# A change to a kernel

A Trainium2 kernel in raw Bass. Each change is traced through the code before it is run; then its result is given, and at the end why.

## The inputs

From the reference program:

~~~python
kernel_name = 'mk_gnn_preln_d2_gnn_r8_896af3'
_drawn_inputs = setup_inputs
def setup_inputs(seed: int=0):
    np.random.seed(seed)
    _w = jnp.asarray
    def _rec_inputs():
        import jax
        import jax.numpy as jnp
        _gk = jax.random.key(seed)
        x = -8.776e-05 + 1 * jax.random.normal(jax.random.fold_in(_gk, 1), (1250, 512), jnp.float32)
        _s = jax.random.randint(jax.random.fold_in(_gk, 2), (20000,), 0, 1250, jnp.int32)
        _d = jax.random.randint(jax.random.fold_in(_gk, 3), (20000,), 0, 1250, jnp.int32)
        _loop = jnp.arange(1250, dtype=jnp.int32)
        src = jnp.concatenate([_s, _d, _loop])
        dst = jnp.concatenate([_d, _s, _loop])
        _o = jnp.argsort(dst, stable=True)
        src = src[_o]
        dst = dst[_o]
        edge_weight = jax.random.uniform(jax.random.fold_in(_gk, 13), (41250,), jnp.float32, 0.0, 0.999998)
        return (x, src, dst, edge_weight)
    x, src, dst, edge_weight = _rec_inputs()
    def _L0_gnn_setup():
        import jax, jax.numpy as jnp
        import numpy as np
        N_NODES = 1250
        N_EDGES = 20000
        D_FEAT = 512
        OUT_CH = 512
        key = jax.random.key(seed)
        k1, k2, k3, k4 = jax.random.split(key, 4)
        x = jax.random.normal(k1, (N_NODES, D_FEAT), dtype=jnp.float32)
        edge_index = jax.random.randint(k2, (N_EDGES, 2), 0, N_NODES, dtype=jnp.int64)
        W = jax.random.normal(k3, (OUT_CH, 2 * D_FEAT), dtype=jnp.float32) / np.sqrt(2 * D_FEAT)
        b = jax.random.normal(k4, (OUT_CH,), dtype=jnp.float32) * 0.01
        return {'x': x, 'edge_index': edge_index, 'num_local_nodes': N_NODES, 'W': W, 'b': b}
    _L0_gnn_all = _L0_gnn_setup()
    _L0_gnn_in = {k: v for k, v in _L0_gnn_all.items() if k in ('W', 'b')}
    del _L0_gnn_all
    def _L1_gnn_setup():
        import jax, jax.numpy as jnp
        import numpy as np
        N_NODES = 12500
        N_EDGES = 50000
        IN_FT = 512
        OUT_FT = 512
        key = jax.random.key(seed)
        k_feat, k_ei, k_ew, k_w, k_a = jax.random.split(key, 5)
        feat = jax.random.normal(k_feat, (N_NODES, IN_FT), dtype=jnp.float32)
        edge_index = jax.random.randint(k_ei, (2, N_EDGES), 0, N_NODES, dtype=jnp.int64)
        edge_weight = jax.random.uniform(k_ew, (N_EDGES,), dtype=jnp.float32)
        bound = float(np.sqrt(6.0 / (IN_FT + OUT_FT)))
        W = jax.random.uniform(k_w, (OUT_FT, IN_FT), dtype=jnp.float32, minval=-bound, maxval=bound)
        alpha = jnp.array(0.25, dtype=jnp.float32)
        return {'feat': feat, 'edge_index': edge_index, 'edge_weight': edge_weight, 'num_nodes': N_NODES, 'W': W, 'alpha': alpha}
    _L1_gnn_all = _L1_gnn_setup()
    _L1_gnn_in = {k: v for k, v in _L1_gnn_all.items() if k in ('W', 'alpha')}
    del _L1_gnn_all
    return {'x': x, 'src': src, 'dst': dst, 'edge_weight': edge_weight, 'L0_gnn_W': _L0_gnn_in['W'], 'L0_gnn_b': _L0_gnn_in['b'], 'L1_gnn_W': _L1_gnn_in['W'], 'L1_gnn_alpha': _L1_gnn_in['alpha']}
def setup_inputs(seed=0):
    import zlib
    import numpy as np
    out = dict(_drawn_inputs(seed))
    spreads = {}
    factors = {'L0_gnn_b': 3.811}
    for name, (base, spread) in spreads.items():
        noise = np.random.default_rng([zlib.crc32(name.encode()), seed]).standard_normal(out[name].shape)
        drawn = base * np.exp(spread * noise) if base else spread * noise
        out[name] = jnp.asarray(drawn.astype(out[name].dtype))
    for name, factor in factors.items():
        out[name] = (out[name] * factor).astype(out[name].dtype)
    return out
~~~

## The kernel

This version passes the check below. Parts that the changes do not touch are left out, as marked.

~~~python
from contextlib import ExitStack
import concourse.bass as bass
from concourse import mybir
ALU = mybir.AluOpType
ACT = mybir.ActivationFunctionType
AX = mybir.AxisListType
F32 = mybir.dt.float32
F32R = mybir.dt.float32r
BF16 = mybir.dt.bfloat16
F16 = mybir.dt.float16
I32 = mybir.dt.int32
U16 = mybir.dt.uint16
# ... lines 13 to 17 left out
NBLK = N // BN
NBKT = NBLK * NBLK
EROWS = 125
ECOLS = E // EROWS
# ... lines 22 to 24 left out
PAIR = 2
# ... lines 26 to 31 left out
NT = MIXC + PURE
AGRP = MGRP + NGRP
# ... lines 34 to 41 left out
RING = 6
CHUNK = 66
NCHUNK = ECOLS // CHUNK
# ... lines 45 to 50 stand in the diff
FIRST = [sum(at < k for at, _ in PE_COLS) for k in range(NCHUNK + 1)]
ACT_BEFORE = [sum(KINDS[k][c] == "A" for k, c in PE_COLS[:q]) for q in range(len(PE_COLS))]
DVE_BEFORE = [sum(KINDS[k][c] == "V" for k, c in PE_COLS[:q]) for q in range(len(PE_COLS))]
# ... lines 54 to 56 left out
SPLIT = (slice(0, 112), slice(112, BN))
X_PARTS = (slice(0, 2), slice(2, NBLK))
BASES_AT, PREFIX_AT, PICK_AT, SLOTS_AT = 4, 9, 14, 30
COUNT_BACK, COPY_BACK = 7, 1
# ... lines 61 to 66 left out
KC = D // P
# ... lines 68 to 74 left out
def build(nc, x, src, dst, edge_weight, w0, b0, w1, alpha, out):
    rows_dram = nc.dram_tensor("edge_rows", [2, AGRP, GRP * P], BF16).ap()
    table_dram = nc.dram_tensor("edge_table", [1 + P * NT, TABLE_FIELDS], F32).ap()
    with ExitStack() as top:
        def sb(name, shape, dt, scope=top, side="left"):
            return scope.enter_context(nc.sbuf_tensor(name, shape, dt, side=side))
        def sem(name):
            return top.enter_context(nc.semaphore(name))
        S = sb("S", [P, NBLK, D], F32)
        ident = sb("ident", [P, P], F32)
# ... lines 85 to 95 left out
        with ExitStack() as digits:
            dig_s = sb("dig_s", [EROWS, NBLK, ECOLS], BF16, digits)
            dig_d = sb("dig_d", [EROWS, NBLK, ECOLS], BF16, digits)
# ... lines 99 to 105 left out
        with ExitStack() as early:
            w_in = sb("w_in", [P, KC, 2 * D], F32, early, "right")
            zeros = sb("zeros", [P, NT, TABLE_FIELDS], F32, early, "right")
            def early_sb(name, shape, dt):
                return sb(name, shape, dt, early, "right")
            ones = early_sb("ones", [P, P], F32)
            before = early_sb("before", [P, P], F32)
# ... lines 113 to 116 left out
            spread_sum = early_sb("spread_sum", [HCOLS * NBLK, NBLK, NBLK], F32)
            zt = early_sb("zt", [EROWS, NBKT], F32)
            tiles_of = early_sb("tiles_of", [EROWS, NBKT], F32)
            tiles_to = early_sb("tiles_to", [EROWS, NBKT], F32)
            tile_base = early_sb("tile_base", [EROWS, NBKT], F32)
            slot_base = early_sb("slot_base", [EROWS, NBKT], F32)
            both = early_sb("both", [EROWS, NMIX], F32)
# ... lines 124 to 132 stand in the diff
        scope_ab = ExitStack()
        a_hi = sb("a_hi", [BN, NBLK * D], F32R, scope_ab, "right")
        a_lo = sb("a_lo", [BN, NBLK * D], F32R, scope_ab, "right")
        b_hi = sb("b_hi", [BN, NBLK * D], F32R, scope_ab, "right")
        b_lo = sb("b_lo", [BN, NBLK * D], F32R, scope_ab, "right")
        with ExitStack() as scope:
            def sb1(name, shape, dt, where=scope):
                return sb(name, shape, dt, where)
# ... lines 141 to 153 left out
            with ExitStack() as ranks:
                hot = sb1("hot", [EROWS + 3, NBKT, CHUNK], BF16, ranks)
# ... lines 156 to 162 left out
            hot_room = sb1("hot_room", [P, NBKT * CHUNK], BF16)
            weight_all = raw[:, :, W_AT]
            iota = sb1("iota", [P, NT + 1], F32)
# ... lines 166 to 175 stand in the diff
            lane = sb1("lane", [EROWS, 2, CHUNK], F32)
            row_no = sb1("row_no", [EROWS, ECOLS], I32)
            mix_no = sb1("mix_no", [EROWS, ECOLS], F32)
            in_mix = sb1("in_mix", [EROWS, CHUNK], BF16)
            bkt_small = sb1("bkt_small", [NBKT, 8], F32)
            w0T = [sb1(f"w0T_{part}", [P, 2 * KC, D], F32R) for part in ("hi", "lo")]
# ... lines 182 to 184 left out
            h1T = [sb1(f"h1T_{part}", [P, KC, BN + 1], F32R) for part in ("hi", "lo")]
            sums = sb1("sums", [BN, 3, NBLK], F32)
            psum = scope.enter_context(nc.psum_tensor("psum1", [P, 8, 512], F32))
            code_ps = psum[:, 0, 0:NT]
            weight_ps = psum[:, 1, 0:NT]
# ... lines 190 to 198 stand in the diff
            dst_in = sem("dst_in")
            weight_in = sem("weight_in")
            x_in = [sem(f"x_in{part}") for part in range(2)]
            w_loaded = sem("w_loaded")
            small_in = sem("small_in")
            consts = sem("consts")
# ... lines 205 to 223 left out
            counted = sem("counted")
            count_out = sem("count_out")
# ... lines 226 to 230 left out
            upper_in = sem("upper_in")
            slot_bases = sem("slot_bases")
# ... lines 233 to 239 stand in the diff
            act_pieces = sem("act_pieces")
            dve_pieces = sem("dve_pieces")
# ... lines 242 to 263 left out
            with nc.Block() as block:
                @block.sync
                def _(sp):
                    for rows in SPLIT:
                        sp.dma_start(src_i[rows], src.rearrange("(p c) -> p c", p=EROWS)[rows]).then_inc(src_in, 16)
                    for part, blocks in enumerate(X_PARTS):
                        for rows in SPLIT:
                            sp.dma_start(S[rows, blocks], x.rearrange("(b p) d -> p b d", p=BN)[rows, blocks]).then_inc(x_in[part], 16)
                        if part == 0:
                            sp.dma_start(w_in[:], w0.rearrange("(o p) i -> p o i", p=P)).then_inc(w_loaded, 16)
                    sp.dma_start(bias_row[:], b0.rearrange("(a d) -> a d", a=1)).then_inc(small_in, 16)
                    sp.dma_start(alpha_t[:], alpha.rearrange("(a d) -> a d", a=1).to_broadcast([P, 1])).then_inc(small_in, 16)
                    sp.wait_ge(cleared, 1)
                    sp.dma_start(table_dram[1:1 + P * NT].rearrange("(p t) f -> p (t f)", p=P),
                                 zeros.rearrange("p t f -> p (t f)")).then_inc(cleared_dram, 16)
# ... lines 279 to 286 stand in the diff
                                         base_up.rearrange("s d c -> s (d c)")).then_inc(upper_in, 16)
                    for k in range(2):
                        sp.wait_ge(scattered[k], 16 * SENT[k])
                    sp.wait_ge(slots_ready, NCHUNK)
                    sp.dma_start(raw.rearrange("p t f -> p (t f)"),
                                 table_dram[1:1 + P * NT].rearrange("(p t) f -> p (t f)", p=P)).then_inc(table_in, 16)
                    sp.wait_ge(table_in, 16)
                    sp.wait_ge(small_in, 32)
                @block.gpsimd
                def _(pool):
                    steps = [0]
                    def own(ins):
                        steps[0] += 1
                        ins.then_inc(pool_own, 1)
                        pool.wait_ge(pool_own, steps[0])
                    pool.iota(iota[:], [[1, NT + 1]], base=0, channel_multiplier=0,
                              allow_small_or_imprecise_dtypes=True).then_inc(consts, 1)
                    own(pool.memset(ones[:], 1.0))
                    pool.affine_select(out=ident[:], in_=ones[:], compare_op=ALU.is_equal, fill=0.0, base=0,
                                       pattern=[[-1, P]], channel_multiplier=1).then_inc(consts, 1)
                    own(pool.affine_select(out=before[:], in_=ones[:], compare_op=ALU.is_gt, fill=0.0, base=0,
                                           pattern=[[1, P]], channel_multiplier=-1))
# ... lines 309 to 314 stand in the diff
                                  allow_small_or_imprecise_dtypes=True))
                    pool.iota(minus_no[:], [[0, 1]], base=-1, channel_multiplier=-1,
                              allow_small_or_imprecise_dtypes=True).then_inc(consts, 1)
                    pool.tensor_copy(ones_r[:], ones[0:2, :]).then_inc(ones_row_r, 1)
                    own(pool.memset(all_one, 1.0))
                    own(pool.tensor_scalar(t1, n_bkt, -(NBLK - 1) / 2, 1.0 / NBLK, ALU.add, ALU.mult))
# ... lines 321 to 325 left out
                    pool.tensor_scalar(dst_coef, src_start, -float(NBLK), 1.0, ALU.mult, ALU.add).then_inc(table_coef, 1)
# ... lines 327 to 353 left out
                def _(dve):
                    steps = [0]
                    def own(ins):
                        steps[0] += 1
                        ins.then_inc(vstep, 1)
                        dve.wait_ge(vstep, steps[0])
                    def hot_of_block(k, s):
                        cols = slice(k * CHUNK, (k + 1) * CHUNK)
                        dve.tensor_tensor(hot[0:EROWS, s * NBLK:(s + 1) * NBLK, :], dig_d[:, :, cols],
                                          dig_s[:, s, cols].unsqueeze(1).to_broadcast([EROWS, NBLK, CHUNK]),
                                          ALU.mult).then_inc(hot_made, 1)
                    def bases(k):
                        dve.wait_ge(count_out, k + 1)
                        if k > 0:
                            dve.wait_ge(carried, k)
                        dve.tensor_tensor_scan(counts.rearrange("s d c -> s (d c)"), keep.rearrange("s d c -> s (d c)"),
# ... lines 370 to 376 stand in the diff
                        dve.tensor_tensor(base_lo[:], counts[:, :, 0:CHUNK], base_hi[:], ALU.subtract).then_inc(base_rows, 1)
                        dve.wait_ge(base_rows, 2 * k + 2)
                        dve.tensor_copy(counts[:, :, 0], counts[:, :, CHUNK]).then_inc(carried, 1)
                    def pick(k, g):
# ... lines 381 to 390 stand in the diff
                    def slots(k):
                        cols = slice(k * CHUNK, (k + 1) * CHUNK)
                        quotient, upper, whole, after = (planes[:, i, :] for i in range(4))
                        tile, at = tile_no[:, k % 2, :], lane[:, k % 2, :]
                        dve.wait_ge(picked, (k + 1) * NPICK)
                        own(dve.tensor_reduce(slot[:], planes.rearrange("p b c -> p c b"), AX.X, ALU.add))
# ... lines 397 to 408 left out
                    def column(q):
# ... lines 410 to 418 left out
                        else:
                            shape = [EROWS, PIECES, TILE]
                            dve.scalar_tensor_tensor(out=lane_piece[r][:], in0=iota[0:EROWS, 0:TILE].unsqueeze(1).to_broadcast(shape),
                                                     scalar=lane[:, k % 2, at:at + 1],
                                                     in1=fields[:, c, PIECE_AT:PIECE_AT + PIECES].unsqueeze(2).to_broadcast(shape),
                                                     op0=ALU.is_equal, op1=ALU.mult).then_inc(dve_pieces, 1)
# ... lines 425 to 437 left out
                    for f, digit in enumerate((dig_s, dig_d)):
                        for v in range(NBLK):
                            dve.tensor_scalar(digit[:, v, :], blk[:, f, :], float(v), None, ALU.is_equal).then_inc(digits_ready, 1)
                    dve.wait_ge(consts, 2)
# ... lines 442 to 447 stand in the diff
                    pair_of = blk_a[:, 1, :]
                    own(dve.tensor_scalar(pair_of, blk[:, 1, :], -0.5, 0.5, ALU.add, ALU.mult))
                    own(dve.tensor_scalar(pair_of, pair_of, MAGIC, 1.0 - MAGIC, ALU.add, ALU.add))
                    dve.scalar_tensor_tensor(out=mix_no[:], in0=blk[:, 0, :], scalar=float(NBP), in1=pair_of, op0=ALU.mult, op1=ALU.add)
# ... lines 452 to 454 left out
                    own(dve.tensor_tensor(masked[:], hist_ps.rearrange("p (d c) -> p d c", d=NBLK),
                                          same_col[:].unsqueeze(1).to_broadcast(shape), ALU.mult))
                    own(dve.tensor_reduce(by_col[:], masked[:], AX.X, ALU.add))
                    shape = [HCOLS * NBLK, NBLK, NBLK]
                    dve.tensor_tensor(spread_sum[:], same_blk[:].unsqueeze(2).to_broadcast(shape),
# ... lines 460 to 466 stand in the diff
                    dve.tensor_scalar(zt_p[:, :, 0], total_p[:, :, 0], -(TILE - 1) / 2, 1.0 / TILE, ALU.add, ALU.mult)
                    own(dve.tensor_reduce(both[:], total_p, AX.X, ALU.add))
                    own(dve.tensor_scalar(zt_p[:, :, 1], both[:], (TILE - 1) / 2 - TILE, 1.0 / TILE, ALU.add, ALU.mult))
# ... lines 470 to 481 left out
                    own(dve.scalar_tensor_tensor(out=start, in0=pair_b, scalar=float(PAIR), in1=first_of_blk,
                                                 op0=ALU.mult, op1=ALU.subtract))
                    by_blk = tile_base.rearrange("p (s d) -> p s d", s=NBLK)
                    dve.tensor_tensor(by_blk, zt.rearrange("p (s d) -> p s d", s=NBLK),
                                      start.unsqueeze(2).to_broadcast([EROWS, NBLK, NBLK]), ALU.add).then_inc(base_ready, 1)
                    dve.wait_ge(base_ready, 1)
                    dve.tensor_scalar(slot_p[:, :, 0], base_p[:, :, 0], float(TILE), None, ALU.mult)
# ... lines 489 to 501 stand in the diff
                    upper_bits = local[:, 0, :]
                    own(dve.scalar_tensor_tensor(out=upper_bits, in0=node_f[:, 0, :], scalar=float(TILE), in1=node_f[:, 1, :],
                                                 op0=ALU.mult, op1=ALU.add))
                    own(dve.scalar_tensor_tensor(out=upper_bits, in0=blk[:, 0, :], scalar=-float(BN * TILE), in1=upper_bits,
                                                 op0=ALU.mult, op1=ALU.add))
# ... lines 507 to 510 left out
                    dve.tensor_scalar(fields[:].bitcast(I32)[:, :, CODE_AT], upper_bits, float(SHIFT_S * TILE + 1) - UPPER,
                                      65536.0, ALU.add, ALU.mult).then_inc(code_ready, 1)
# ... lines 513 to 520 left out
                    for k in range(NCHUNK):
                        for i in range(FIRST[k + 1] - FIRST[k]):
                            q = FIRST[k] + i
                            column(q)
                            if k == 0 and i == 1:
# ... lines 526 to 528 left out
                                dve.tensor_tensor(shift[0:BN, :], neg_mean[0:BN, :], rstd[0:BN, :], ALU.mult).then_inc(rstd_ready, 1)
                            b, stage = divmod(q - REST_AT, STEP)
                            if stage == 0 and 0 <= b < NBLK:
                                low_of_h(b)
# ... lines 533 to 540 stand in the diff
                                    if i == PICK_AT + g // 2 * 2:
                                        pick(k + 1, g)
                                if i == SLOTS_AT:
# ... lines 544 to 559 left out
                    own(dve.scalar_tensor_tensor(out=local_d[:, 0:MIXC], in0=odd[:], scalar=1.0, in1=local_d[:, 0:MIXC],
                                                 op0=ALU.add, op1=ALU.mult))
                    dve.tensor_scalar(local_o[:], local_d[:, 0:MIXC], -1.0, None, ALU.mult)
                @block.tensor
                def _(pe):
                    def count(k, cols):
                        for c in cols:
# ... lines 567 to 574 stand in the diff
                        n = k * NPICK + g
# ... lines 576 to 582 stand in the diff
                        pe.matmul(psum[0:EROWS, 3 + n % 3, 0:nb * CHUNK], before_b[0:EROWS + 3, 0:EROWS],
                                  hot[:, g * PICK:g * PICK + nb, :].rearrange("p b c -> p (b c)"),
                                  start=True, stop=True).then_inc(prefixed, 1)
                    def place(q):
# ... lines 587 to 592 left out
                        for f in range(PIECES):
                            mm = pe.matmul(code_ps if f == 0 else weight_ps, lane_piece[r][:, f, :], hot_tile[r][:],
                                           start=(q == 0 and f < 2), stop=True, skip_group_check=True)
                        mm.then_inc(placed, 1)
                    def turn_w(i):
                        if i >= 2:
                            pe.wait_ge(w_lo, i - 1)
                        for o in range(KC):
                            mm = pe.matmul(psum[:, 6 + i % 2, o * P:(o + 1) * P], w_in[:, o, i * P:(i + 1) * P], ident[:],
                                           start=(o == 0), stop=(o == KC - 1), skip_group_check=True)
                        mm.then_inc(w_ps, 1)
# ... lines 604 to 612 left out
                    def turn_h(b):
# ... lines 614 to 616 left out
                        for c in range(KC):
                            mm = pe.transpose(turn_ps[:, c, :], h1[:, c * P:(c + 1) * P], ident[0:BN, 0:BN])
                        mm.then_inc(h_ps, 1)
                    def product(b, m, c):
# ... lines 621 to 633 left out
                        mm = pe.matmul(ps, h1T[1][:, c, 0:BN], w0T[0][:, m * KC + c, :], start=False, stop=(c == KC - 1))
                        if c == KC - 1:
                            mm.then_inc(ab_ps, 1)
# ... lines 637 to 643 left out
                    for g in range(ECOLS // HCOLS):
                        cols = slice(g * HCOLS, (g + 1) * HCOLS)
                        mm = pe.matmul(hist_ps, by_group[:, g].rearrange("p s c -> p (s c)"), dig_d[:, :, cols],
                                       start=(g == 0), stop=(g == ECOLS // HCOLS - 1))
                    mm.then_inc(hist_done, 1)
# ... lines 649 to 664 left out
                    pe.wait_ge(count_out, 2)
                    for k in range(NCHUNK):
                        last = FIRST[k + 1] - FIRST[k] - 1
                        for i in range(last + 1):
# ... lines 669 to 679 left out
                            part = i - last + COUNT_BACK
# ... lines 681 to 685 left out
                            elif i == 6:
# ... lines 687 to 689 left out
                                pe.matmul(psum[0:1, 4, 0:PURE], all_one, started[:], start=True, stop=True)
                                pe.matmul(psum[0:1, 5, 0:PURE // PAIR], src_start, started[:, 0:PURE:PAIR],
                                          start=True, stop=True).then_inc(tables_ps, 1)
                @block.scalar
                def _(act):
                    def copy_counts(k):
# ... lines 696 to 709 stand in the diff
                            return
                        r = q % RING
                        c = k * CHUNK + at
                        act.wait_ge(col_hot, ACT_BEFORE[q] + 1)
                        for f in range(PIECES):
                            ins = act.activation(lane_piece[r][:, f, :], hot_lane[r][:], ACT.Copy,
                                                 scale=fields[:, c, PIECE_AT + f:PIECE_AT + f + 1])
                        ins.then_inc(act_pieces, 1)
# ... lines 718 to 720 left out
                    def out_of_psum(b, m, part, done):
                        act.copy((a_hi, b_hi, a_lo, b_lo)[2 * part + m][:, b * D:(b + 1) * D],
                                 psum[0:BN, AB_BANK[m], :]).then_inc(done, 1)
# ... lines 724 to 726 left out
                    act.wait_ge(consts, 3)
                    act.copy(ident_b[:], ident[:])
                    act.copy(before_b[:], before[:]).then_inc(act_own, 1)
                    act.mul(minus_ident[:], ident[:], -1.0).then_inc(act_own, 1)
                    for v in range(NBLK):
                        act.wait_ge(digits_ready, v + 1)
                        ins = act.copy(by_group[:, :, v, :], dig_s[:, v, :].rearrange("p (g c) -> p g c", c=HCOLS))
                    ins.then_inc(grouped, 1)
                    steps = [2]
                    def step(ins):
                        steps[0] += 1
                        ins.then_inc(act_own, 1)
# ... lines 739 to 747 left out
                    def turned_weights(pair):
                        for i in (2 * pair, 2 * pair + 1):
                            act.wait_ge(w_ps, i + 1)
                            act.copy(w0T[0][:, i, :], psum[:, 6 + i % 2, :]).then_inc(w_hi, 1)
                        for i in (2 * pair, 2 * pair + 1):
                            act.wait_ge(w_low, i + 1)
                            act.copy(w0T[1][:, i, :], psum[:, 6 + i % 2, :]).then_inc(w_lo, 1)
                    act.wait_ge(act_own, 2)
                    act.wait_ge(x_in[0], 32)
                    moments(range(2))
                    copy_counts(0)
                    turned_weights(0)
                    act.wait_ge(mix_bases, 1)
                    act.activation(base_up.rearrange("s (q k) c -> s q (k c)", k=2),
                                   mix_at[:].unsqueeze(2).to_broadcast([NBLK, NBP, 2 * CHUNK]), ACT.Copy,
                                   bias=-float(MID_TILE) * UPPER, scale=UPPER).then_inc(upper_row, 1)
# ... lines 764 to 773 left out
                    for k in range(NCHUNK):
                        for i in range(FIRST[k + 1] - FIRST[k]):
# ... lines 776 to 779 left out
                            for b in range(NBLK):
# ... lines 781 to 785 left out
                                if stage == ROUND_AT:
                                    act.wait_ge(h_ps, b + 1)
                                    act.copy(h1T[0][:, :, 0:BN], turn_ps).then_inc(hT_hi, 1)
# ... lines 789 to 806 left out
        M = sb("M", [BN, NBKT, BN], F32, scope_m)
# ... lines 808 to 823 left out
        edge_ps = [psum_scope.enter_context(nc.psum_tensor(f"edge_ps{k}", [P, D], F32)) for k in range(GRP)]
        node_ps = [psum_scope.enter_context(nc.psum_tensor(f"node_ps{k}", [BN, D], F32)) for k in range(2)]
        m_ps = [psum_scope.enter_context(nc.psum_tensor(f"m_ps{h}", [BN, PAIR, 2, OHW], F32)) for h in range(2)]
# ... lines 827 to 862 left out
        psum = tail.enter_context(nc.psum_tensor("psum3", [P, 8, 512], F32))
# ... lines 864 to 893 left out
        with nc.Block() as block:
            @block.sync
            def _(sp):
                for f, row in enumerate((row_d, row_s)):
                    sp.wait_ge(rows_out, f + 1)
                    sp.dma_start(rows_dram[f], row[:]).then_inc(rows_stored[f], 16)
                for g in range(1, AGRP):
                    for f in range(2):
                        k = (g - 1) % SPREADS * 2 + f
                        if g == 1:
                            sp.wait_ge(rows_stored[f], 16)
                        if g == 2 and f == 0:
                            sp.wait_ge(first_spread, 2)
                        if g > SPREADS:
                            had = g - SPREADS
                            sp.wait_ge(squared, squares_before(had) + (f + 1 if had < NGRP else 3 - f))
                        at = row_of(g)
                        sp.dma_start(spread[k][:], rows_dram[f, at:at + 1, :].to_broadcast([BN, GRP * P])).then_inc(spread_in[k], 16)
                sp.wait_ge(edge_ready, PURE + NMIX)
                sp.dma_start(w1_in[:], w1.rearrange("(o p) i -> p o i", p=P)).then_inc(w1_loaded, 16)
                for b in range(NBLK):
                    sp.wait_ge(out_ready, b + 1)
                    for rows in SPLIT:
                        sp.dma_start(out[b * BN:(b + 1) * BN, :][rows], result[b % 2][rows]).then_inc(stored[b % 2], 16)
                for k in range(2):
                    sp.wait_ge(stored[k], 32 * (NBLK // 2))
            @block.gpsimd
            def _(pool):
# ... lines 922 to 927 left out
                def weigh(g, k, h, first=False):
# ... lines 929 to 932 left out
                    for f, part in enumerate((weight_h[:].bitcast(F32), weight_l)):
                        pool.tensor_tensor(hot_w[h][:, :, f, :], hot_d[k][:, 0, h * PAIR:(h + 1) * PAIR, :],
                                           part[:, bass.ds(g * GRP + (MIXC + h * PAIR), PAIR)].unsqueeze(2)
                                           .to_broadcast([P, PAIR, OHW]), ALU.mult).then_inc(hots_w, 1)
                def add_weights(g, h, first=False):
                    at = offsets(g, h)
                    pool.wait_ge(m_joined, g * 2 + h + 1)
                    for j in range(PAIR):
# ... lines 941 to 944 left out
                        part = M.rearrange("p b n -> p (b n)")[:, bass.ds(at[j], BN)]
                        pool.tensor_tensor(part, part, pair_w[h][:, j, 0, 0:BN], ALU.add).then_inc(m_added, 1)
# ... lines 947 to 959 left out
                def weigh_mixed(m):
# ... lines 961 to 968 left out
                    for f, part in enumerate((weight_h[:].bitcast(F32), weight_l)):
                        pool.tensor_tensor(hot_w[h][:, f], hot_d[(NGRP + u) % 2][:, :, j, :],
                                           part[:, m:m + 1].unsqueeze(2).to_broadcast([P, 2, OHW]), ALU.mult).then_inc(mix_weighed, 1)
# ... lines 972 to 977 left out
            def _(pe):
# ... lines 979 to 984 left out
                def weights(g, k, h, first=False):
# ... lines 986 to 988 left out
                    for j in range(PAIR):
                        mm = pe.matmul(m_ps[h][:, j], hot_s[k][:, h * PAIR + j, 0:BN], hot_w[h][:, j], start=True, stop=True)
                    mm.then_inc(m_ready, 1)
# ... lines 992 to 1027 left out
                for f, local in enumerate((local_d, local_s)):
                    for j in range(GRP):
                        mm = pe.transpose(edge_ps[f][0:AGRP, j * P:(j + 1) * P], local[:, j:NT:GRP], ident[:])
                    mm.then_inc(rows_ps, 1)
# ... lines 1032 to 1076 left out
                def weights_mixed(m):
# ... lines 1078 to 1084 left out
                    for f in range(2):
                        mm = pe.matmul(m_ps[h][:, 0], hot_s[k][:, j, 0:BN], hot_w[h][:, f], start=f == 0, stop=f == 1)
                    mm.then_inc(mix_ps, 1)
# ... lines 1088 to 1103 left out
                def turn_h(b):
# ... lines 1105 to 1107 left out
                    for c in range(KC):
                        mm = pe.transpose(psum[:, 4 + b % 2, c * BN:(c + 1) * BN], h2[b % 2][:, c * P:(c + 1) * P],
                                          ident[0:BN, 0:BN])
                    mm.then_inc(h2_ps, 1)
                def turn_w1(i):
                    for o in range(KC):
                        mm = pe.transpose(psum[:, i, o * P:(o + 1) * P], w1_in[:, o, i * P:(i + 1) * P], ident[:])
                    mm.then_inc(w1_ps, 1)
# ... lines 1116 to 1125 left out
                for b in range(NBLK):
# ... lines 1127 to 1133 left out
                    for c in range(KC):
                        if b == 0:
                            pe.wait_ge(w1_lo, c + 1)
                        mm = product(psum[0:BN, 6 + b % 2, :], [part[:, c, 0:BN] for part in h2T[b % 2]],
                                     [part[:, c, :] for part in w1T], c == 0, c == KC - 1)
                    mm.then_inc(g_ps, 1)
                for d in range(NBLK):
# ... lines 1141 to 1143 left out
                    for s in range(NBLK):
                        if d == 0:
                            pe.wait_ge(g_lo, s + 1)
                        mm = product(psum[0:BN, d % 8, :], [part[:, s, 0:BN] for part in M_d[d % 2]],
                                     [part[:, s, :] for part in G], s == 0, s == NBLK - 1)
                    mm.then_inc(out_ps, 1)
            @block.scalar
            def _(act):
# ... lines 1152 to 1157 left out
                def one_hot_of(n, hot):
                    act.wait_ge(squared, n)
                    act.activation(hot[:], square[:], ACT.Relu, bias=1.0, scale=-1.0).then_inc(turned, 1)
                def copy_weights(g, h, first=False):
# ... lines 1162 to 1164 left out
                    act.copy(pair_w[h][:], m_ps[h][:]).then_inc(m_copied, 1)
# ... lines 1166 to 1209 left out
                for f, row in enumerate((row_d, row_s)):
                    act.wait_ge(rows_ps, f + 1)
                    act.copy(row[:], edge_ps[f][0:AGRP, :]).then_inc(rows_out, 1)
# ... lines 1213 to 1231 left out
                def high_of_m(d):
                    act.copy(M_d[d % 2][0][:, :, 0:BN], blocks_of_m(d)).then_inc(m_hi, 1)
                def high_of_h2(b):
                    act.wait_ge(h2_ps, b + 1)
                    act.copy(h2T[b % 2][0][:, :, 0:BN],
                             psum[:, 4 + b % 2, 0:KC * BN].rearrange("p (c n) -> p c n", c=KC)).then_inc(h2_hi, 1)
                def high_of_w1(i):
                    act.wait_ge(w1_ps, i + 1)
                    act.copy(w1T[0][:, i, :], psum[:, i, :]).then_inc(w1_hi, 1)
# ... lines 1241 to 1253 left out
                for b in range(NBLK):
# ... lines 1255 to 1263 left out
                    if b >= 1:
                        act.wait_ge(g_ps, b)
                        act.copy(G[0][:, b - 1, :], psum[0:BN, 6 + (b - 1) % 2, :]).then_inc(g_hi, 1)
# ... lines 1267 to 1269 left out
                act.copy(G[0][:, NBLK - 1, :], psum[0:BN, 6 + (NBLK - 1) % 2, :]).then_inc(g_hi, 1)
# ... lines 1271 to 1275 left out
            def _(dve):
# ... lines 1277 to 1337 left out
                def rest(b):
# ... lines 1339 to 1342 left out
                    dve.scalar_tensor_tensor(out=shift[0:BN, lo:hi], in0=mv[:, lo:hi, 0], scalar=-1.0,
                                             in1=rstd[0:BN, lo:hi], op0=ALU.mult, op1=ALU.mult).then_inc(rstd3, 1)
# ... lines 1345 to 1442 left out
                for b in range(NBLK):
# ... lines 1444 to 1452 left out
                    dve.tensor_scalar(neg_part[:], o, 0.0, alpha_t[0:BN, :], ALU.min, ALU.mult).then_inc(out_step, 1)
# ... lines 1454 to 1476 left out
~~~

## The check

Each version is built for the chip and then run in the instruction-level simulator with its race detector on. The run must end, and the outputs must be finite and agree with the reference within bounds. A version can fail by a data race, a semaphore race, a deadlock, NaN or inf, wrong values, a read of memory that it has not written, or a refusal by the build. The simulator fills memory that was never written with NaN and refuses most reads of bytes that still belong to an earlier tile.

## Change 1, to the kernel above

~~~diff
--- before.py
+++ after.py
@@ -45,6 +45,9 @@
 PICK = 7
 NPICK = -(-NBKT // PICK)
 HCOLS = 11
+NHALF = NBLK // 2
+HALVES = (slice(0, NBLK), slice(32, 32 + NBLK))
+HPART = 32 + NBLK
 KINDS = ["AADADADADAVDADAADADADAADADADVADAD" * 2] * (NCHUNK - 1) + ["DAADVADADAV" * 6]
 PE_COLS = [(k, c) for k in range(NCHUNK) for c in range(CHUNK) if KINDS[k][c] != "D"]
 DMA_COLS = [(k, c) for k in range(NCHUNK) for c in range(CHUNK) if KINDS[k][c] == "D"]
@@ -124,9 +127,10 @@
             own_mix = early_sb("own_mix", [NBLK, NBLK, NBP], F32)
             mix_at = early_sb("mix_at", [NBLK, NBP], F32)
             base_up = early_sb("base_up", [NBLK, NBLK, CHUNK], BF16)
+            own_mask = early_sb("own_mask", [HPART, NBLK], F32)
             blk_small = early_sb("blk_small", [EROWS, 6, NBLK], F32)
             ones_row = early_sb("ones_row", [EROWS, NBKT], F32)
-            own_base = early_sb("own_base", [NBLK, NBLK, NBLK], F32)
+            own_base = early_sb("own_base", [HPART, NBLK, NBLK], F32)
             bias_row = early_sb("bias_row", [1, D], F32)
             bias_part = [sb(f"bias_{part}", [1, D], F32R, early, "right") for part in ("hi", "lo")]
             by_group = early_sb("by_group", [EROWS, ECOLS // HCOLS, NBLK, HCOLS], BF16)
@@ -166,10 +170,10 @@
             minus_ident = sb1("minus_ident", [P, P], F32R)
             ones_r = sb1("ones_r", [2, P], F32R)
             before_b = sb1("before_b", [P, P], BF16)
-            keep = sb1("keep", [NBLK, NBLK, CHUNK + 1], BF16)
-            counts = sb1("counts", [NBLK, NBLK, CHUNK + 1], F32)
-            base_hi = sb1("base_hi", [NBLK, NBLK, CHUNK], BF16)
-            base_lo = sb1("base_lo", [NBLK, NBLK, CHUNK], BF16)
+            keep = sb1("keep", [HPART, NHALF, CHUNK + 1], BF16)
+            counts = sb1("counts", [HPART, NHALF, CHUNK + 1], F32)
+            base_hi = sb1("base_hi", [HPART, NHALF, CHUNK], BF16)
+            base_lo = sb1("base_lo", [HPART, NHALF, CHUNK], BF16)
             planes = sb1("planes", [EROWS, PICK, CHUNK], F32)
             slot = sb1("slot", [EROWS, CHUNK], F32)
             tile_no = sb1("tile_no", [EROWS, 2, CHUNK], F32)
@@ -190,9 +194,8 @@
             hist_ps = psum[0:HCOLS * NBLK, 0, 0:HCOLS * NBLK]
             total_ps = psum[0:EROWS, 1, 0:NBKT]
             base_col_ps = psum[0:NBKT, 1, 128:129]
-            HALF = CHUNK // 2
-            def count_ps(k):
-                return [psum[0:NBLK, bank, 0:HALF * NBLK] for bank in ((0, 2) if k == 1 else (4, 5))]
+            def count_bank(k):
+                return 2 if k == 1 else 4
             turn_ps = psum[:, 2, 0:KC * BN].rearrange("p (c n) -> p c n", c=KC)
             AB_BANK = (7, 6)
             src_in = sem("src_in")
@@ -233,7 +236,6 @@
             rows_in = sem("rows_in")
             hot_made = sem("hot_made")
             prefixed = sem("prefixed")
-            planes_clear = sem("planes_clear")
             picked = sem("picked")
             slots_ready = sem("slots_ready")
             col_hot = sem("col_hot")
@@ -279,8 +281,9 @@
                     for k in range(NCHUNK):
                         for r, part in enumerate((base_hi, base_lo)):
                             sp.wait_ge(base_rows, 2 * k + r + 1)
-                            sp.dma_start(hot[EROWS + r:EROWS + r + 1].rearrange("p (s d) c -> p s (d c)", s=NBLK),
-                                         part.rearrange("s d c -> s (d c)")).then_inc(rows_in, 16)
+                            for h, own in enumerate(HALVES):
+                                sp.dma_start(hot[EROWS + r:EROWS + r + 1].rearrange("p (s h d) c -> p h s (d c)", s=NBLK, h=2)[:, h],
+                                             part[own].rearrange("s d c -> s (d c)")).then_inc(rows_in, 16)
                         if k == 0:
                             sp.wait_ge(upper_row, 1)
                             sp.dma_start(hot[EROWS + 2:EROWS + 3].rearrange("p (s d) c -> p s (d c)", s=NBLK),
@@ -309,6 +312,7 @@
                     pool.affine_select(out=before[:], in_=before[:], compare_op=ALU.is_gt, fill=1.0, base=EROWS,
                                        pattern=[[0, P]], channel_multiplier=-1).then_inc(consts, 1)
                     pool.memset(zeros[:], 0.0).then_inc(cleared, 1)
+                    pool.memset(counts[:], 0.0).then_inc(consts, 1)
                     own(pool.memset(keep[:], 1.0))
                     pool.memset(keep[:, :, 0], 0.0).then_inc(consts, 1)
                     own(pool.iota(n_bkt, [[0, 1]], base=0, channel_multiplier=1,
@@ -370,7 +374,7 @@
                                                counts.rearrange("s d c -> s (d c)"), 0.0, ALU.mult,
                                                ALU.add).then_inc(scan_step, 1)
                         if k > 0:
-                            dve.wait_ge(rows_in, 32 * k)
+                            dve.wait_ge(rows_in, 64 * k)
                         dve.wait_ge(scan_step, k + 1)
                         dve.tensor_copy(base_hi[:], counts[:, :, 0:CHUNK]).then_inc(base_rows, 1)
                         dve.wait_ge(base_rows, 2 * k + 1)
@@ -381,10 +385,12 @@
                         n = k * NPICK + g
                         nb = min(PICK, NBKT - g * PICK)
                         dve.wait_ge(prefixed, n + 1)
-                        if g > 0:
-                            dve.wait_ge(picked, n)
-                        else:
-                            dve.wait_ge(planes_clear, k + 1)
+                        if g == 0:
+                            dve.tensor_tensor(planes.rearrange("p b c -> p (b c)"),
+                                              hot[0:EROWS, 0:PICK, :].rearrange("p b c -> p (b c)"),
+                                              psum[0:EROWS, 3 + n % 3, 0:PICK * CHUNK], ALU.mult).then_inc(picked, 1)
+                            return
+                        dve.wait_ge(picked, n)
                         dve.copy_predicated(planes[:, 0:nb, :].rearrange("p b c -> p (b c)"),
                                             hot[0:EROWS, g * PICK:g * PICK + nb, :].rearrange("p b c -> p (b c)").bitcast(U16),
                                             psum[0:EROWS, 3 + n % 3, 0:nb * CHUNK]).then_inc(picked, 1)
@@ -442,6 +448,7 @@
                     by = ident[0:HCOLS * NBLK, 0:HCOLS * NBLK].rearrange("p (s c) -> p s c", s=NBLK)
                     dve.tensor_reduce(same_col[:], by.rearrange("p s c -> p c s"), AX.X, ALU.add).then_inc(dconst, 1)
                     dve.tensor_reduce(same_blk[:], by, AX.X, ALU.add).then_inc(dconst, 1)
+                    dve.tensor_tensor(own_mask[:], ident[0:HPART, HALVES[0]], ident[0:HPART, HALVES[1]], ALU.add)
                     dve.wait_ge(digits_ready, 2 * NBLK)
                     for s in range(5):
                         hot_of_block(0, s)
@@ -460,7 +467,6 @@
                                       by_col[:].unsqueeze(1).to_broadcast(shape), ALU.mult).then_inc(spread_done, 1)
                     hot_of_block(0, 5)
                     dve.tensor_copy(iota_h[:], iota[:, 0:P])
-                    dve.memset(planes[:], 0.0).then_inc(planes_clear, 1)
                     dve.wait_ge(totals, 1)
                     by_pair = [t.rearrange("p (q k) -> p q k", k=2) for t in (total_ps, zt, tiles_of, tile_base, slot_base)]
                     total_p, zt_p, tiles_p, base_p, slot_p = by_pair
@@ -489,13 +495,16 @@
                     dve.scalar_tensor_tensor(out=slot_p[:, :, 1], in0=base_p[:, :, 0], scalar=float(TILE),
                                              in1=total_p[:, :, 0], op0=ALU.mult, op1=ALU.add).then_inc(slot_bases, 1)
                     dve.wait_ge(slot_bases, 1)
-                    own(dve.tensor_tensor(own_base[:], slot_base.rearrange("p (s d) -> p s d", s=NBLK)[0:NBLK],
-                                          ident[0:NBLK, 0:NBLK].unsqueeze(2).to_broadcast([NBLK, NBLK, NBLK]), ALU.mult))
-                    own(dve.tensor_reduce(counts[:, :, 0], own_base.rearrange("p s d -> p d s"), AX.X, ALU.add))
+                    own(dve.tensor_tensor(own_base[:], slot_base.rearrange("p (s d) -> p s d", s=NBLK)[0:HPART],
+                                          own_mask[:].unsqueeze(2).to_broadcast([HPART, NBLK, NBLK]), ALU.mult))
+                    for h, part in enumerate(HALVES):
+                        own(dve.tensor_reduce(counts[part, :, 0],
+                                              own_base[part, :, h * NHALF:(h + 1) * NHALF].rearrange("p s d -> p d s"),
+                                              AX.X, ALU.add))
                     own(dve.tensor_tensor(own_mix[:], base_p.rearrange("p (s q) k -> p s q k", s=NBLK)[0:NBLK, :, :, 1],
                                           ident[0:NBLK, 0:NBLK].unsqueeze(2).to_broadcast([NBLK, NBLK, NBP]), ALU.mult))
                     dve.tensor_reduce(mix_at[:], own_mix.rearrange("p s q -> p q s"), AX.X, ALU.add).then_inc(mix_bases, 1)
-                    dve.wait_ge(consts, 5)
+                    dve.wait_ge(consts, 6)
                     bases(0)
                     for s in range(6, NBLK):
                         hot_of_block(0, s)
@@ -533,8 +542,6 @@
                             if k + 1 < NCHUNK:
                                 if i < NBLK:
                                     hot_of_block(k + 1, i)
-                                if i == NBLK:
-                                    dve.memset(planes[:], 0.0).then_inc(planes_clear, 1)
                                 if i == BASES_AT:
                                     bases(k + 1)
                                 for g in range(NPICK):
@@ -567,8 +574,9 @@
                             if c == 0 and k > 1:
                                 pe.wait_ge(picked, k * NPICK)
                             at = k * CHUNK + c
-                            mm = pe.matmul(count_ps(k)[c // HALF][:, (c % HALF) * NBLK:(c % HALF + 1) * NBLK],
-                                           dig_s[:, :, at], dig_d[:, :, at], start=True, stop=True)
+                            for h, own in enumerate(HALVES):
+                                mm = pe.matmul(psum[own, count_bank(k), c * NHALF:(c + 1) * NHALF],
+                                               dig_s[:, :, at], dig_d[:, h * NHALF:(h + 1) * NHALF, at], start=True, stop=True)
                         if CHUNK - 1 in cols:
                             mm.then_inc(counted, 1)
                     def prefix(k, g):
@@ -576,7 +584,7 @@
                         nb = min(PICK, NBKT - g * PICK)
                         if g == 0:
                             pe.wait_ge(hot_made, (k + 1) * NBLK)
-                            pe.wait_ge(rows_in, 32 * (k + 1))
+                            pe.wait_ge(rows_in, 64 * (k + 1))
                             pe.wait_ge(upper_in, 16)
                         if n >= 3:
                             pe.wait_ge(picked, n - 2)
@@ -696,14 +704,10 @@
                         act.wait_ge(counted, k + 1)
                         if k > 0:
                             act.wait_ge(carried, k)
-                        if k == 1:
-                            for h in range(2):
-                                ins = act.copy(counts[:, :, 1 + h * HALF:1 + (h + 1) * HALF],
-                                               count_ps(k)[h].rearrange("s (c d) -> s d c", d=NBLK))
-                            ins.then_inc(count_out, 1)
-                            return
-                        act.copy(counts[:, :, 1:CHUNK + 1].rearrange("s d (h c) -> s d h c", h=2),
-                                 psum[0:NBLK, 4:6, 0:HALF * NBLK].rearrange("s h (c d) -> s d h c", d=NBLK)).then_inc(count_out, 1)
+                        for own in HALVES:
+                            ins = act.copy(counts[own, :, 1:CHUNK + 1],
+                                           psum[own, count_bank(k), 0:CHUNK * NHALF].rearrange("s (c d) -> s d c", d=NHALF))
+                        ins.then_inc(count_out, 1)
                     def pieces(q):
                         k, at = PE_COLS[q]
                         if KINDS[k][at] != "A":
~~~

### Trace

1. The hunks in order.
 - Constants: `NHALF`, `HALVES`, `HPART`. With 1250 nodes in blocks of 125, NBLK = 10 and NBKT = 100. So NHALF = 5, HALVES are partitions 0–9 and 32–41, and HPART = 42.
 - Early tiles: new `own_mask` [42,10]; `own_base` grows from 10 to 42 partitions.
 - `keep`, `counts`, `base_hi`, `base_lo`: from 10 partitions by 10 groups to 42 partitions by 5 groups.
 - `count_ps` (two banks) becomes `count_bank` (bank 2 for k = 1, else 4). `planes_clear` is gone.
 - SP: two DMAs per row part; `rows_in` rises 64 per chunk.
 - Pool: `memset(counts[:], 0.0)` increments `consts`.
 - DVE: `rows_in` waits use 64; `pick` at g = 0 multiplies instead of clear plus predicate; `own_mask` is built; base seeding is split by halves; the `consts` wait goes from 5 to 6; two planes memsets go.
 - PE: two count matmuls per column; prefix waits 64(k+1).
 - ACT: `copy_counts` makes two copies per chunk.

2. Is the count layout right? For column c and half h, `dig_s[:, :, at]` is [125,10] and the moving slice is [125,5], so [10,5] lands at columns 5c to 5c+4. c = 0 uses 0–4, c = 33 uses 165–169, c = 65 uses 325–329. That is 330 fp32 = 1320 bytes, within one 2 KiB bank. The ACT view "s (c d) -> s d c" gives [10,5,66], matching `counts[own, :, 1:67]`.

3. Do the two halves disturb each other in one bank? Each matmul is a complete group, so a cleared bit costs no sum. The Trainium skill's PSUM page makes the zero region bank × quadrant, and partitions 0 and 32 are separate quadrants and legal column tiles. `mm.then_inc(counted, 1)` sits on the last matmul; the TensorE page has matmuls completing in program order, so both halves are covered.

4. Are banks 4 and 2 free? Prefix uses banks 3 + n % 3. Chunk 2's count waits `picked` ≥ 30, so picks n = 0..29 are done. `prefix(2, g)` needs `rows_in` 192, which follows the copied counts. For k = 1 the old code also used bank 2, and the new span is again 330 columns. Bank 0 is dropped.

5. Do the `rows_in` values add up? Each chunk has 2 parts × 2 halves × 16 = 64. Chunk 0 ends at 64, chunk 2 at 192, chunk 4 at 320. DVE's wait `64 * k` precedes the overwrite of `base_hi`, and SP cannot start chunk k's DMAs before `base_rows` 2k+1, so no later DMA can fill the count. The destination view "p (s h d) c -> p h s (d c)" indexed at h gives [1,10,330] against [10,330]; offset s·660 + h·330 matches bucket 10s + 5h + d.

6. Does the removed planes clear leave stale data? At g = 0, `planes` is [125,7,66] and all seven planes are written, as nb = 7. `hot` is 0 or 1 and the prefix is finite, so the product equals the selected value or zero. `dve.wait_ge(prefixed, n + 1)` also covers `hot`. The removed `planes_clear` wait was only for the removed memset. For g = 1 to 14, `dve.wait_ge(picked, n)` orders the accumulation. PSUM supplies only one tensor input. The last group has nb = 2, unchanged.

7. Is `own_mask` right and ordered? Row p < 10 takes ident[p, 0:10]; row 32 + s takes ident[32+s, 32:42]; rows 10–31 are zero. It follows `dve.wait_ge(consts, 2)`, the ident increment. Several later `own(...)` waits sit between it and its reader on the in-order DVE queue. `slot_base` has 125 rows, and the diagonal extraction already read rows as replicas; the line filling `total_ps` is left out. The reduces give [10,5] for d = 0–4 and 5–9.

8. Who fills `counts` partitions 10–31, which the scan now reads? Only the Pool memset. Pool's `consts` sequence is iota 1, ident 2, before 3, counts memset 4, keep 5, minus_no 6. The wait for 6 stands before `bases(0)`, so the scan sees zeros there and `keep` ready.

9. The memset covers all of `counts`, though, including partitions 0–9 and 32–41. Who else writes those before that wait? DVE's two `own(dve.tensor_reduce(counts[part, :, 0], ...))` are issued before `dve.wait_ge(consts, 6)`. The only printed Pool wait ahead of them is `consts` 2. `totals`, `base_ready` and `slot_bases` come from PE and DVE, and none is incremented by Pool after the memset.

10. The same question for ACT. `copy_counts(0)` writes columns 1–66 after `act.wait_ge(consts, 3)`, `act_own`, `x_in[0]` and `counted` ≥ 1. `consts` 3 is the `before` affine_select, ahead of `memset(zeros[:])` and the counts memset. `counted` comes from PE matmuls on digits. Pool's later signals (`consts` 5 and 6, `ones_row_r`, `table_coef`) appear in no printed wait on either path.

11. Could a transitive chain close it? It would need PE, DVE or ACT to observe Pool past `consts` 3 in left-out lines such as 470–481 or 649–664. What is visible points the other way: the wait for the last constant is placed just before `bases(0)`, where `keep` is first needed. The engines run independently by the architecture page, so Pool being early in practice is no order. If late, the memset would erase seeds and counts.

12. Remaining places: `copy_counts(k)` for k > 0 waits `carried`; the scan's row length 5·67 matches `keep`; SBUF footprints shrink except 40 bytes for `own_mask`. Nothing else fails.

13. Weighed: the layout, banks and counts close. The memset of `counts` against the DVE reduces and ACT's first copies is two writes to the same bytes with no printed ordering. A race detector should report that before any value is compared, unless an unseen wait closes it. The forecast is a data race.

Verdict before the run: it fails with a data race (chance of passing: 24 in 100).

### Result

The version failed with a data race.

~~~text
RaceCondition: Single-core race (core 0)
WRITE(counts) without proper synchronization with prior op WRITE(counts) which is Pool instruction #12, but this WRITE is only synchronized with Pool instructions through #10.
Prior Instruction I-113 :  PL Memset out=[dt.float32@counts_set:[[335, 42], [1, 335]]] mode=Const constant=0  update:S[consts]++1
Current Instruction I-3870 : ACT TensorCopy wait:S[counted]>=1 out=[dt.float32@counts_set+1:[[335, 10], [67, 5], [1, 66]]] in=[dt.float32@psum1_set+2048:[[4096, 10], [1, 5], [5, 66]]] 
~~~

## Trying a fix

Steps 9 and 10 found it: Pool #12 is `pool.memset(counts[:], 0.0)`; I-3870, released by `counted` ≥ 1, is ACT's first `copy_counts(0)` copy, ordered only through Pool #10. Placing the memset before ident's increment covers both ACT and the DVE reduces.

~~~diff
--- before.py
+++ after.py
@@ -305,4 +305,5 @@
                     pool.iota(iota[:], [[1, NT + 1]], base=0, channel_multiplier=0,
                               allow_small_or_imprecise_dtypes=True).then_inc(consts, 1)
+                    pool.memset(counts[:], 0.0)
                     own(pool.memset(ones[:], 1.0))
                     pool.affine_select(out=ident[:], in_=ones[:], compare_op=ALU.is_equal, fill=0.0, base=0,
@@ -313,5 +314,4 @@
                                        pattern=[[0, P]], channel_multiplier=-1).then_inc(consts, 1)
                     pool.memset(zeros[:], 0.0).then_inc(cleared, 1)
-                    pool.memset(counts[:], 0.0).then_inc(consts, 1)
                     own(pool.memset(keep[:], 1.0))
                     pool.memset(keep[:, :, 0], 0.0).then_inc(consts, 1)
@@ -505,5 +505,5 @@
                                           ident[0:NBLK, 0:NBLK].unsqueeze(2).to_broadcast([NBLK, NBLK, NBP]), ALU.mult))
                     dve.tensor_reduce(mix_at[:], own_mix.rearrange("p s q -> p q s"), AX.X, ALU.add).then_inc(mix_bases, 1)
-                    dve.wait_ge(consts, 6)
+                    dve.wait_ge(consts, 5)
                     bases(0)
                     for s in range(6, NBLK):
~~~

The `counts` memset now precedes the `own` wait on `ones`, hence the ident and `before` increments. DVE's `consts` 2 and ACT's `consts` 3 both cover it, and `consts` again totals 5. The memset carries no increment and relies on Pool finishing in order. The remaining risk is a hidden fault: `pick` at g = 0 now overwrites `planes` where the cleared memset once stood, after left-out lines of `slots`. That weighs less than the closed ordering. Chance of passing: 84 in 100.

The patched version passed the check.

The pass confirms that the clear, moved ahead of the ident and `before` increments, is ordered before ACT's copies and the DVE reduces; the patched version was not run on a chip. It cures the fault by a real order and keeps the whole split into halves. Every constant that Pool makes after `iota` now stands behind the clear. No run tested the DVE side alone. No further place to mend shows.

## Why change 1 failed

The rule comes from the Trainium skill's overview: engines run independently, and unsynchronized access to the same memory is a real hazard. A wait on `consts` covers a Pool write only if that write carries the last counted increment or stands before it.

In the passing kernel `counts` had no memset. Its column 0 came from the DVE reduce and the rest from ACT, so no Pool wait was needed there. A late memset on a chip would erase counts or seeds.

The trace in hindsight. The forecast was right. Steps 8 to 11 decided it, and they hold. The result settles step 11's doubt for ACT: no left-out wait ordered its copy behind the clear. The DVE pair of step 9 was never reported by itself; the patched version orders it too, so its pass does not show whether a left-out wait already did. Step 9's origin of `totals` rested on left-out lines, as did the fill of `total_ps` in step 7.

To carry over. When a whole-tile clear is added on one engine to cover a gap in a tile, check that every other engine's first write to that tile, not only its reader, is ordered after the clear, by the clear's own increment or by a later one that covers it.
